# A change to a kernel

A Trainium2 kernel in raw Bass. Each change is traced through the code before it is run; then its result is given, and at the end why.

## The inputs

From the reference program:

~~~python
kernel_name = 'mk_conv_attn_hybrid_d2_conv_nchw384_r2_b14d8f'
~~~

The reference program's inputs, by name, type and shape:

~~~text
x: float32 [4, 192, 32, 32]
L0_conv_x_proj_weight: float32 [4, 38, 192]
L0_conv_dt_projs_weight: float32 [4, 192, 6]
L0_conv_dt_projs_bias: float32 [4, 192]
L0_conv_A_logs: float32 [768, 16]
L0_conv_Ds: float32 [768]
L0_conv_ln_weight: float32 [192]
L0_conv_ln_bias: float32 [192]
L1_attn_qkv_w: float32 [576, 192]
L1_attn_qkv_b: float32 [576]
L1_attn_proj_w: float32 [192, 192]
L1_attn_proj_b: float32 [192]
L1_attn_bias_table: float32 [19, 12]
L1_ffn_gate_w: float32 [192, 4]
L1_ffn_gate_b: float32 [4]
L1_ffn_w1: float32 [4, 192, 768]
L1_ffn_b1: float32 [4, 768]
L1_ffn_w2: float32 [4, 768, 192]
L1_ffn_b2: float32 [4, 192]
~~~

## The kernel

This version passes the check below. Parts that the changes do not touch are left out, as marked.

~~~python
from contextlib import ExitStack
import concourse.bass as bass
from concourse import mybir
F32 = mybir.dt.float32
BF16 = mybir.dt.bfloat16
ALU = mybir.AluOpType
ACT = mybir.ActivationFunctionType
AX = mybir.AxisListType
NB = 4
D = 192
HC = 96
HH = WW = 32
L = HH * WW
CH = 512
K = 4
N = 16
R = 6
GN_CH = 6
DD = 8
BLK = 32
NBLK = HC // BLK
SUB = BLK // DD
TILES = HC // DD
UNITS = 2 * K
# ... lines 25 to 30 left out
TAIL = D - 128
START = 1
COL_DTB, COL_DS, COL_LNW, COL_LNB, COL_Q, COL_K, COL_PB = 0, 8, 16, 18, 20, 22, 24
NCOL = 26
class Own:
    def __init__(self, eng, sem):
        self.eng, self.sem, self.n = eng, sem, 0
# ... lines 38 to 43 left out
def prepare(nc, w, s):
    with ExitStack() as ctx:
        def sb(name, shape, dt=F32):
            return ctx.enter_context(nc.sbuf_tensor(name, shape, dt))
        sems = []
        def sem(name):
            sems.append(nc.alloc_semaphore(name))
            return sems[-1]
        rows = sb("rows", [NCOL, HC])
# ... lines 53 to 71 left out
        with nc.Block() as block:
            @block.sync
            def _(sp):
                for b in range(NB):
                    sp.dma_start(s.X[:, b, :, :], w.x[b].rearrange("(f p) h w -> p f (h w)", p=HC)).then_inc(x_in[b], 16)
            @block.scalar
            def _(act):
# ... lines 79 to 84 left out
                for at, src, n in vec:
                    act.dma_start(rows[at:at + n, :], src).then_inc(rows_in, 16)
                act.dma_start(wx[:], w.wx.rearrange("k c d -> c k d")).then_inc(wx_in, 16)
                act.dma_start(a_exp[:].rearrange("p (g n) -> p g n", n=SUB),
                              w.alog.rearrange("(g d) (q n) -> (d q) g n", d=BLK, q=4)).then_inc(a_in, 16)
                act.dma_start(wdt_rows[:], w.wdt.rearrange("k (f p) r -> p (k f) r", p=HC)).then_inc(wdt_in, 16)
                act.wait_ge(a_in, 16)
                nc.scalar.activation(a_exp[:], a_exp[:], ACT.Exp).then_inc(aexp, 1)
# ... lines 93 to 103 left out
            def _(pool):
# ... lines 105 to 130 left out
                for r in range(2):
                    v = s.b_sel[:, r, :, :].rearrange("p n (d q) -> p n d q", q=4)
                    for part in range(QPART):
                        step(pool.affine_select(out=v, in_=v, compare_op=ALU.not_equal, fill=1.0,
                                                base=-(2 * N * part + N * r), pattern=[[-1, SUB], [0, BLK], [-SUB, 4]],
                                                channel_multiplier=1))
                step(pool.memset(s.state_sel[:], 0.0))
                for q in range(4):
                    m = pool.affine_select(out=s.state_sel[:], in_=s.state_sel[:], compare_op=ALU.not_equal, fill=1.0,
                                           base=-q, pattern=[[-4, BLK]], channel_multiplier=1)
                    if q < 3:
# ... lines 142 to 148 stand in the diff
                pe.wait_ge(rows_in, 6 * 16)
                pe.transpose(ps[0:HC, 0, 0:NCOL], rows[:], s.ident[0:NCOL, 0:NCOL]).then_inc(pe_small, 1)
                pe.wait_ge(wx_in, 16)
                for k in range(K):
# ... lines 153 to 175 left out
            def _(v):
# ... lines 177 to 199 left out
                v.tensor_tensor(spread[:], spread[:], mv[:, :, 1], ALU.add).then_inc(var_in, 1)
# ... lines 201 to 205 left out
                v.sem_inc(shift_ready, 1)
# ... lines 207 to 216 left out
                own(v.tensor_scalar(s.a_neg[:], a_exp[:], -1.0, None, ALU.mult))
                own.wait()
                own(v.tensor_reduce(s.d_sum[:], s.cols[:, COL_DS:COL_DS + 8].rearrange("p (k f) -> p f k", f=2),
                                    AX.X, ALU.add))
# ... lines 221 to 223 left out
def scan(nc, w, s):
    with ExitStack() as ctx:
        def sb(name, shape, dt=F32):
            return ctx.enter_context(nc.sbuf_tensor(name, shape, dt))
# ... lines 228 to 233 stand in the diff
        rows = sb("rows_bc", [3 * 2 * N, L])
        b_stack = sb("b_stack", [3 * 2 * N, 2, L], BF16)
        c_rep = sb("c_rep", [128, SUB, L])
        dt_rep = sb("dt_rep", [128, RR, L])
# ... lines 238 to 244 stand in the diff
        B_ROWS, C_ROWS, R_ROWS = slice(0, 2 * N), slice(2 * N, 4 * N), slice(4 * N, 6 * N)
        dt_in = [sem(f"dt_in{i}") for i in range(RR)]
        dtu_in = [sem(f"dtu_in{i}") for i in range(RR)]
        c_in = [sem(f"c_in{i}") for i in range(SUB)]
        decay_ready = sem("decay_ready")
        b_spread = sem("b_spread")
        dbu_ready = sem("dbu_ready")
        scan_done = sem("scan_done")
        hc_ready = sem("hc_ready")
        summed = sem("summed")
        y_taken = sem("y_taken")
# ... lines 256 to 258 left out
        dt_stored, dtu_stored, c_stored = sem("dt_stored"), sem("dtu_stored"), sem("c_stored")
        row_proj, row_taken = sem("row_proj"), sem("row_taken")
        hi_ready, rest_ready = sem("hi_ready"), sem("rest_ready")
        mid_ready, lo_ready = sem("mid_ready"), sem("lo_ready")
        xt_half = sem("xt_half")
# ... lines 264 to 283 stand in the diff
            @block.tensor
            def _(pe):
                pe.sem_inc(scan_done, S0)
                pe.sem_inc(summed, 2 + START)
                for first in (y_taken, hc_ready):
                    pe.sem_inc(first, START)
# ... lines 290 to 293 left out
                def z_side(q, b, ui):
                    if q >= 4:
                        return
                    c, h = q // 2, q % 2
                    nb, nu = unit_ahead(b, ui)
                    p, f, r, k = order(nu)
# ... lines 300 to 306 stand in the diff
                        return
                    c, h = (q - 8) // 2, q % 2
                    nb, p, m = row_step(b, ui)
# ... lines 310 to 316 stand in the diff
                        if trip == 0 and r == 0:
                            pe.wait_ge(y_taken, pair + (1 + START))
                        pe.wait_ge(hc_ready, n * TILES + (TILES + 3 * trip + 3 + START))
                    for j in range(NBLK):
                        m = pe.matmul(psY[BLK * j:BLK * j + BLK, c, :], s.state_sel[:],
                                      hs[:, h_slot(ui, 3 * trip + j), CH * c:CH * c + CH],
                                      start=(trip == (first or 0) and (r == 0 or first is not None)),
                                      stop=(trip == SUB - 1 and r == 1))
# ... lines 325 to 334 left out
                for c in range(2):
                    sum_states(-1, UNITS - 1, -1, 1, 1, c, first=1)
                with pe.Fori(0, NB, 1) as b:
                    for ui in range(UNITS):
                        n = b * UNITS + ui
                        pair = b * (UNITS // 2) + ui // 2
                        p, f, r, k = order(ui)
                        if ui in (0, 4):
                            pe.wait_ge(lo_ready, b * 2 + (p + 1))
                        for t in range(TILES):
                            nq = t // NBLK
                            for c in range(2):
# ... lines 347 to 360 stand in the diff
                                    else:
                                        sum_states(n - 1, (ui - 1) % UNITS, pair - 1, 1, t // 3 + 2, c)
                for trip in (2, 3):
                    for c in range(2):
                        sum_states(NB * UNITS - 1, UNITS - 1, NB * UNITS // 2 - 1, 1, trip, c)
            @block.scalar
            def _(act):
                def z_side(t, nu, n1):
                    p, f, r, k = order(nu)
                    if t in (1, 2):
                        c = t - 1
                        cs = slice(CH * c, CH * c + CH)
# ... lines 373 to 378 left out
                        nc.scalar.activation(soft[:, cs], psP[0:HC, c, :], ACT.Abs, bias=bias).then_inc(z_taken, 1)
                    if t == 3:
                        act.wait_ge(z_taken, n1 * 2 + 2)
                        nc.scalar.activation(soft[:], soft[:], ACT.Exp, scale=-1.0).then_inc(exp_own, 1)
                        act.wait_ge(exp_own, n1 + 1)
                        nc.scalar.activation(soft[:], soft[:], ACT.Ln, bias=s.one[0:HC, :]).then_inc(log_ready, 1)
                def row_evict(c, m):
                    act.wait_ge(row_proj, m * 2 + (c + 1))
                    nc.scalar.copy(rows[0:4 * N, CH * c:CH * c + CH], psP[0:4 * N, c, :]).then_inc(row_taken, 1)
                def row_hi(p, m):
                    act.wait_ge(row_taken, m * 2 + 2)
                    nc.scalar.copy(b_stack[B_ROWS, p, :], rows[B_ROWS, :]).then_inc(hi_ready, 1)
                def row_mid(p, m):
                    act.wait_ge(rest_ready, m + 1)
                    nc.scalar.copy(b_stack[R_ROWS, p, :], rows[R_ROWS, :]).then_inc(mid_ready, 1)
                def row_side(t, b, ui):
                    if ui in (2, 6):
                        nb, p, m = row_step(b, ui)
                        if t in (6, 7):
                            if t == 6:
                                act.wait_ge(c_stored, m * 16)
                                act.wait_ge(rest_ready, m)
                            row_evict(t - 6, m)
                        if t == 8:
                            last = b * UNITS if p else b * UNITS + 4
                            act.wait_ge(scan_done, last * (2 * TILES) + S0)
                            row_hi(p, m)
                    if ui in (3, 7) and t == 4:
                        nb, p, m = row_step(b, ui)
                        row_mid(p, m)
                def read_y(n, pair, b, ui):
                    p, f, r, k = order(ui)
                    if p == 0:
                        nc.scalar.activation(s.Y[:, b, f, :], s.X[:, b, f, :], ACT.Identity,
# ... lines 413 to 419 stand in the diff
                row_hi(0, 0)
                for t in (1, 2):
                    z_side(t, 0, 0)
                row_mid(0, 0)
                z_side(3, 0, 0)
                with act.Fori(0, NB, 1) as b:
                    for ui in range(UNITS):
                        n = b * UNITS + ui
                        p, f, r, k = order(ui)
                        for t in range(TILES):
                            nq, j = t // NBLK, t % NBLK
# ... lines 431 to 438 stand in the diff
                            if t == 7 and r == 0:
                                read_y(n - 1, b * (UNITS // 2) + ui // 2 - 1, b if ui else (b + (NB - 1)) % NB, (ui - 1) % UNITS)
                            if ui == UNITS - 1 and t in (5, 6):
# ... lines 442 to 453 stand in the diff
                    pool.sem_inc(add_begun, 1)
                    if p == 0:
                        pool.wait_ge(y_begun, b * 2 + (f + 1))
# ... lines 457 to 466 stand in the diff
                        n = b * UNITS + ui
                        p, f, r, k = order(ui)
                        nb, nu = unit_ahead(b, ui)
                        np_, nf = order(nu)[0:2]
                        for t in range(TILES):
                            nq = t // NBLK
                            if t % NBLK == 0:
                                pool.wait_ge(c_in[nq], n * 16 + 16)
# ... lines 475 to 480 stand in the diff
                                pool.wait_ge(log_ready, n + 2)
                                pool.tensor_tensor(dt[:], dt[:], soft[:], ALU.add).then_inc(dt_ready, 1)
# ... lines 483 to 489 stand in the diff
                                _nb, p, m = row_step(b, ui)
                                pool.wait_ge(hi_ready, m + 1)
                                pool.sem_inc(alone, 1)
                                pool.wait_ge(hc_ready, n * TILES + (t + 1 + TILES + START))
                                pool.tensor_tensor(rows[R_ROWS, :], rows[B_ROWS, :], b_stack[B_ROWS, p, :],
                                                   ALU.subtract).then_inc(rest_ready, 1)
                                pool.wait_ge(rest_ready, m + 1)
                                pool.sem_inc(alone, 1)
                            if ui in (3, 7) and t == 6:
                                _nb, p, m = row_step(b, ui)
                                pool.wait_ge(mid_ready, m + 1)
                                pool.sem_inc(alone, 1)
                                pool.wait_ge(hc_ready, n * TILES + (t + 1 + TILES + START))
                                pool.tensor_tensor(b_stack[C_ROWS, p, :], rows[R_ROWS, :], b_stack[R_ROWS, p, :],
                                                   ALU.subtract).then_inc(lo_ready, 1)
                                pool.wait_ge(lo_ready, m + 1)
                                pool.sem_inc(alone, 1)
                add_y(NB * UNITS - 1, NB * UNITS // 2 - 1, NB - 1, UNITS - 1)
            @block.vector
            def _(v):
                def product(n, ui, q, b):
# ... lines 511 to 521 stand in the diff
                v.wait_ge(hi_ready, 1)
                v.tensor_tensor(rows[R_ROWS, :], rows[B_ROWS, :], b_stack[B_ROWS, 0, :], ALU.subtract).then_inc(rest_ready, 1)
                v.wait_ge(mid_ready, 1)
                v.tensor_tensor(b_stack[C_ROWS, 0, :], rows[R_ROWS, :], b_stack[R_ROWS, 0, :], ALU.subtract
                                ).then_inc(lo_ready, 1)
                v.wait_ge(log_ready, 1)
                v.tensor_tensor(dt[:], dt[:], soft[:], ALU.add).then_inc(dt_ready, 1)
                v.wait_ge(dt_ready, 1)
                v.tensor_tensor(soft[:], dt[:], s.X[:, 0, 0, :], ALU.mult).then_inc(dtu_ready, 1)
                for h in range(2):
                    v.tensor_copy(xt[:, h, :].rearrange("p (w h) -> p w h", w=WW),
                                  s.X[:, 0, h, :].rearrange("p (h w) -> p w h", h=HH)).then_inc(xt_half, 1)
                with v.Fori(0, NB, 1) as b:
                    for ui in range(UNITS):
                        n = b * UNITS + ui
                        p, f, r, k = order(ui)
                        product(n, ui, 0, b)
# ... lines 539 to 545 stand in the diff
                                v.wait_ge(summed, n * SUB + (SUB + q // 6))
                            if q % 6 == 4:
# ... lines 548 to 566 stand in the diff
                    sp.dma_start(s.dt_dram[par, i], tile[:]).then_inc(done, 16)
                def spread_rows(i, par, rep, landed, ui, j):
                    src = s.dt_dram[par, i, BLK * j:BLK * j + BLK, :].unsqueeze(1).broadcast_to([BLK, 4, L])
                    sp.dma_start(rep[:, rep_slot(ui, j), :], src).then_inc(landed[rep_slot(ui, j)], 16)
                def load_dt(ui, j):
                    spread_rows(0, ui % 2, dt_rep, dt_in, ui, j)
                def load_dtu(ui, j):
# ... lines 574 to 583 stand in the diff
                store(0, 0, dt, dt_stored)
                sp.wait_ge(dtu_ready, 1)
                store(1, 0, soft, dtu_stored)
                sp.wait_ge(dt_stored, 16)
                load_dt(0, 0)
                sp.wait_ge(dtu_stored, 16)
                load_dtu(0, 0)
                for j in (1, 2):
                    load_dt(0, j)
                    load_dtu(0, j)
# ... lines 594 to 599 stand in the diff
                        nu = (ui + 1) % UNITS
# ... lines 601 to 606 stand in the diff
                            sp.wait_ge(c_stored, b * 32 + (32 if nu else 48))
                            sp.sem_inc(turn_seen, 1)
                        c_free(0)
                        load_c(nu, 0)
# ... lines 611 to 613 left out
                        sp.sem_inc(turn_seen, 1)
                        sp.wait_ge(decay_ready, n * TILES + 1)
                        load_dt(nu, 0)
                        c_free(1)
                        load_c(nu, 1)
                        if ui in (2, 6):
                            _nb, p, m = row_step(b, ui)
                            sp.wait_ge(row_taken, m * 2 + 2)
                            store_c(p)
                        for j in (1, 2):
                            sp.wait_ge(decay_ready, n * TILES + (9 + j))
# ... lines 625 to 638 stand in the diff
                    slot = rep_slot(0, j)
                    sp.wait_ge(dt_in[slot], rep_count(NB, 0, j))
                    sp.wait_ge(dtu_in[slot], rep_count(NB, 0, j))
# ... lines 642 to 647 stand in the diff
            return ctx.enter_context(nc.sbuf_tensor(tag + name, shape, dt))
        def sem(name):
            return ctx.enter_context(nc.semaphore(tag + name))
        both = sb("both", [HC, 2, CH])
# ... lines 652 to 663 left out
        with nc.Block() as block:
# ... lines 665 to 699 left out
            def _(act):
                nc.scalar.preload_act_table_set("natural_log_exp_and_others")
                for i in range(STEPS + 1):
# ... lines 703 to 709 left out
                    if i:
# ... lines 711 to 716 left out
                        nc.scalar.activation(d, d, ACT.Exp, scale=-0.5).then_inc(dev_ready, 1)
# ... lines 718 to 720 left out
            def _(pool):
                if "clear" in more:
                    more["clear"](pool)
                for i in range(STEPS + 1):
                    if i < STEPS:
                        if i >= 2:
                            pool.wait_ge(mean_ready, i - 1)
                        pool.tensor_tensor(both[:, i % 2, :], part(src, i, 0), part(src, i, 1), ALU.add).then_inc(both_ready, 1)
                    if i:
                        pool.wait_ge(squared, i)
                        q = sq[:, (i - 1) % 2, :, :]
                        pool.tensor_tensor(q[:, 0, :], q[:, 0, :], q[:, 1, :], ALU.add).then_inc(sq_ready, 1)
# ... lines 733 to 765 left out
def qkv(nc, w, s):
    with ExitStack() as ctx:
        def sb(name, shape, dt=F32):
            return ctx.enter_context(nc.sbuf_tensor(name, shape, dt))
        def sem(name):
            return ctx.enter_context(nc.semaphore(name))
# ... lines 772 to 815 left out
        with nc.Block() as block:
            @block.sync
            def _(sp):
                sp.dma_start(w_rows[:], w.qkvw.rearrange("(m p) d -> p m d", p=HC)).then_inc(w_in, 16)
                sp.dma_start(vb[:], w.qkvb[2 * D:3 * D].rearrange("(o d) -> o d", o=1).broadcast_to([128, D])).then_inc(vb_in, 16)
# ... lines 821 to 823 left out
                sp.dma_start(last_row[:], w.table[18:19, :].broadcast_to([19, HEADS])).then_inc(last_in, 16)
# ... lines 825 to 834 left out
                for i, rows in enumerate((s.first_rows, s.last_rows)):
                    for part in range(QPART):
                        sp.dma_start(rows[19 * part:19 * part + 19, :], pick[:, i, :]).then_inc(corner_in, 16)
# ... lines 838 to 845 left out
            def _(pool):
                def add_halves(c):
# ... lines 848 to 850 left out
                    pool.tensor_tensor(both[:, c % 2, :], y[:, 0, :], y[:, 1, :], ALU.add).then_inc(both_ready, 1)
                def add_squares(c):
                    pool.wait_ge(squared, c + 1)
                    q = sq[:, c % 2, :, :]
                    pool.tensor_tensor(q[:, 0, :], q[:, 0, :], q[:, 1, :], ALU.add).then_inc(sq_ready, 1)
# ... lines 856 to 925 left out
            def _(act):
# ... lines 927 to 931 left out
                def invert(c):
# ... lines 933 to 938 left out
                    nc.scalar.activation(d, d, ACT.Exp, scale=-0.5).then_inc(dev_ready, 1)
# ... lines 940 to 943 left out
                for i in range(NQ):
# ... lines 945 to 957 left out
                    nc.scalar.copy(parts[:, i % SLOTS, 0, :], val[:, i % SLOTS, :]).then_inc(hi_ready, 1)
                    if i:
                        act.wait_ge(rest_ready, i)
                        nc.scalar.copy(parts[:, (i - 1) % SLOTS, 1, :], rest[:, (i - 1) % SLOTS, :]).then_inc(mid_ready, 1)
                act.wait_ge(rest_ready, NQ)
                nc.scalar.copy(parts[:, (NQ - 1) % SLOTS, 1, :], rest[:, (NQ - 1) % SLOTS, :]).then_inc(mid_ready, 1)
# ... lines 964 to 1034 left out
def attention(nc, w, s):
    with ExitStack() as ctx:
        def sb(name, shape, dt=F32):
            return ctx.enter_context(nc.sbuf_tensor(name, shape, dt))
        def sem(name):
            return ctx.enter_context(nc.semaphore(name))
# ... lines 1041 to 1061 left out
        R = 3
# ... lines 1063 to 1099 left out
        with nc.Block() as block:
# ... lines 1101 to 1159 left out
            def _(pe):
# ... lines 1161 to 1217 left out
                def half_of(b, hg, qc, before):
                    half = b * (2 * NHG) + (2 * hg + qc)
                    nb, nhg, ni = step_ahead(b, hg, 1 + qc)
# ... lines 1221 to 1262 left out
            def _(act):
# ... lines 1264 to 1271 left out
                def invert_sums(use):
                    act.wait_ge(misc_taken, use + 1)
                    nc.scalar.activation(rec[:], rec[:], ACT.Exp, scale=-1.0).then_inc(rec_ready, 1)
                nc.scalar.preload_act_table_set("natural_log_exp_and_others")
                def half_of(b, hg, qc, before):
# ... lines 1277 to 1280 left out
                    for kt in range(KT):
                        sl = half * KT + kt
                        act.wait_ge(pv_done, sl + START)
                        for head in range(GH):
                            act.wait_ge(s2_ready, sl * GH + (head + 1))
                            bank = (((2 * hg + qc) * KT + kt) * GH + head) % R
                            nc.scalar.activation(P[:, kt % 2, head, :], ps2[:, bank, :], ACT.Exp).then_inc(exp_done, 1)
# ... lines 1288 to 1305 left out
            def _(v):
                def tile_max(i, u, slot):
                    v.wait_ge(s1_ready, i * MAXES + (u + 1))
                    v.reduce_max(mx[:, slot, u:u + 1], ps1[:, (slot * MAXES + u) % R, :], AX.X).then_inc(max_done, 1)
                def join_chunks(i, slot):
                    v.wait_ge(max_done, i * MAXES + (MAXES + R - 1))
                    v.reduce_max(top[:], mx[:, slot, :].rearrange("p (t c) -> p t c", c=2), AX.X).then_inc(top_ready, 1)
# ... lines 1313 to 1320 left out
                def add_projection(b, x):
# ... lines 1322 to 1324 left out
                    v.tensor_tensor(y, y, psM[0:HC, :], ALU.add).then_inc(misc_taken, 1)
# ... lines 1326 to 1329 left out
                def half_of(b, hg, qc, before):
                    half = b * (2 * NHG) + (2 * hg + qc)
                    nb, nhg, ni = step_ahead(b, hg, 1 + qc)
# ... lines 1333 to 1390 left out
def experts(nc, w, s):
    with ExitStack() as ctx:
        def sb(name, shape, dt=F32):
            return ctx.enter_context(nc.sbuf_tensor(name, shape, dt))
        def sem(name):
            return ctx.enter_context(nc.semaphore(name))
# ... lines 1397 to 1424 left out
        with nc.Block() as block:
            @block.sync
            def _(sp):
# ... lines 1428 to 1432 left out
                for c in range(2):
                    sp.wait_ge(stored[c], 16 * NB + START)
            @block.tensor
            def _(pe):
                pe.sem_inc(h_done, HT - 1 + START)
                pe.sem_inc(e_ready, CT + START)
                for c in range(2):
                    pe.sem_inc(stored[c], START)
                pe.sem_inc(e_taken, 1 + START)
                pe.sem_inc(summed, 1)
# ... lines 1443 to 1456 left out
                def hidden(b, c, e, n, half):
                    for i, t in enumerate(TURN):
                        pe.wait_ge(h_done, n * HT + i + START)
# ... lines 1460 to 1463 left out
                    for t in TURN:
                        rows = slice(TAIL * (t % 2), TAIL * (t % 2) + TAIL)
                        pe.matmul(psH[:, t, :], s.w1_tail[rows, e, t // 2, :], s.z_tail[rows, b, CH * c:CH * c + CH],
                                  start=False, stop=True).then_inc(h_ready, 1)
                def outputs(e, n):
                    pe.wait_ge(h_done, n * HT + (2 * HT - 1) + START)
                    for tt in range(CT):
                        pe.wait_ge(e_taken, n * CT + tt + START)
# ... lines 1472 to 1475 left out
                def turn_back(b, c, n):
                    pe.wait_ge(e_taken, n * CT + (CT + 1) + START)
                    pe.wait_ge(h_done, n * HT + (HT - 1 + HT * (2 - c)) + START)
# ... lines 1479 to 1494 left out
            def _(act):
                act.wait_ge(own, 2)
                nc.scalar.activation(pr[:], pr[:], ACT.Exp).then_inc(exp_ready, 1)
                with act.Fori(0, NB, 1) as b:
                    for c in range(2):
                        for e in range(EXPERTS):
                            n = b * (2 * EXPERTS) + (c * EXPERTS + e)
                            act.wait_ge(b1_turned, 2)
                            for i, t in enumerate(TURN):
                                act.wait_ge(h_ready, n * HT + (i + 1))
                                if i == 0:
                                    act.wait_ge(e_ready, n * CT + START)
# ... lines 1507 to 1509 left out
            def _(v):
# ... lines 1511 to 1517 left out
                for g in range(2):
                    v.tensor_scalar(logit_t[:, g, :], psH[:, g, :], gate_b[:, 0:1], None, ALU.add).then_inc(logits_taken, 1)
# ... lines 1520 to 1546 left out
                with v.Fori(0, NB, 1) as b:
                    for c in range(2):
                        for e in range(EXPERTS):
                            n = b * (2 * EXPERTS) + (c * EXPERTS + e)
                            for tt in range(CT):
                                g = gate[:, b, c, tt, e:e + 1]
                                a = acc[:, c, tt, :]
                                if e == 0:
                                    v.tensor_scalar(a, b2[:, 0, :], g, None, ALU.mult).then_inc(acc_set, 1)
                                    for x in range(1, EXPERTS):
                                        v.wait_ge(acc_set, (b * 2 + c) * (CT * EXPERTS) + (tt * EXPERTS + x))
                                        v.scalar_tensor_tensor(out=a, in0=b2[:, x, :], scalar=gate[:, b, c, tt, x:x + 1],
                                                               in1=a, op0=ALU.mult, op1=ALU.add).then_inc(acc_set, 1)
                                    v.wait_ge(acc_set, (b * 2 + c) * (CT * EXPERTS) + (tt * EXPERTS + EXPERTS))
                                else:
                                    v.wait_ge(e_taken, n * CT + (tt - CT + 2) + START)
                                v.wait_ge(e_ready, n * CT + (CT + tt + 1) + START)
                                v.scalar_tensor_tensor(out=a, in0=psE[:, tt % 2, 0:D], scalar=g, in1=a,
                                                       op0=ALU.mult, op1=ALU.add).then_inc(e_taken, 1)
                        v.wait_ge(turned, b * 2 + (c + 1))
                        v.wait_ge(stored[c], b * 16 + START)
# ... lines 1568 to 1571 left out
def program(nc, ins, out):
# ... lines 1573 to 1576 left out
    with ExitStack() as ctx:
        def sb(name, shape, dt=F32):
            return ctx.enter_context(nc.sbuf_tensor(name, shape, dt))
        s = Views()
        s.Y = sb("Y", [HC, NB, 2, L])
        s.cols = sb("cols", [HC, NCOL])
        s.ident = sb("ident", [128, 128])
        s.ident_bf = sb("ident_bf", [128, 128], BF16)
        s.average = sb("average", [HC, HC])
        s.sum_sel = sb("sum_sel", [128, 128])
        s.one = sb("one", [128, 1])
# ... lines 1588 to 1600 stand in the diff
            s.a_neg = sb2("a_neg", [128, HC])
            s.b_sel = sb2("b_sel", [3 * 2 * N, 2, SUB, 128], BF16)
            s.state_sel = sb2("state_sel", [128, BLK])
            prepare(nc, w, s)
            scan(nc, w, s)
        with ExitStack() as c2:
            def sb2(name, shape, dt=F32):
                return c2.enter_context(nc.sbuf_tensor(name, shape, dt))
            s.w_proj = sb2("w_proj", [128, 3, D])
            s.corner_q = sb2("corner_q", [QPART * 19, HEADS, 19], BF16)
# ... lines 1611 to 1621 left out
        with ExitStack() as c2:
            def sb2(name, shape, dt=F32):
                return c2.enter_context(nc.sbuf_tensor(name, shape, dt))
# ... lines 1625 to 1657 left out
~~~

## The check

Each version is built for the chip and then run in the instruction-level simulator with its race detector on. The run must end, and the outputs must be finite and agree with the reference within bounds. A version can fail by a data race, a semaphore race, a deadlock, NaN or inf, wrong values, a read of memory that it has not written, or a refusal by the build. The simulator fills memory that was never written with NaN and refuses most reads of bytes that still belong to an earlier tile.

## Change 1, to the kernel above

~~~diff
--- before.py
+++ after.py
@@ -142,7 +142,6 @@
                         step(m)
                 m.then_inc(masks, 1)
                 pool.memset(s.Y[:, NB - 1, 1, :], 0.0)
-                pool.memset(s.X[:, NB, :, :], 0.0)
             @block.tensor
             def _(pe):
                 pe.wait_ge(gp, 3)
@@ -228,6 +227,10 @@
         def sem(name):
             return ctx.enter_context(nc.semaphore(name))
         HR, DR, UR, RR = 8, 4, 4, 4
+        POOL_TILES = (9, 11)
+        MADE = len(POOL_TILES)
+        AHEAD = 4
+        SPREAD = 2 * (TILES - MADE)
         xt = sb("xt", [HC, 2, L])
         dt = sb("dt", [HC, L])
         soft = sb("soft", [HC, L])
@@ -238,7 +241,9 @@
         dtu_rep = sb("dtu_rep", [128, RR, L])
         decay = sb("decay", [128, DR, L])
         hs = sb("hs", [128, HR, L])
-        y_new = sb("y_new", [HC, L])
+        b_rep = sb("b_rep", [128, L])
+        du = sb("du", [128, MADE, L])
+        y_new = du[0:HC, 0, :]
         psU = ctx.enter_context(nc.psum_tensor("psU", [128, UR, CH], F32))
         psY = ctx.enter_context(nc.psum_tensor("psY", [128, 2, CH], F32))
         psP = ctx.enter_context(nc.psum_tensor("psP", [128, 2, CH], F32))
@@ -264,20 +269,31 @@
         dtu_begun, turn_seen = sem("dtu_begun"), sem("turn_seen")
         alone, y_added, add_begun = sem("alone"), sem("y_added"), sem("add_begun")
         y_begun = sem("y_begun")
+        b_in, du_ready, du_begun = sem("b_in"), sem("du_ready"), sem("du_begun")
         S0 = 2 * DR + START
         def order(ui):
             p, f, r = ui // 4, ui // 2 % 2, ui % 2
             return p, f, r, p + 2 * r
         def source(nb, p):
-            return (lambda h, lo, n=CH: xt[:, h, lo:lo + n]) if p else (lambda h, lo, n=CH: s.X[:, nb, h, lo:lo + n])
+            return (lambda h, lo, n=CH: xt[:, h, lo:lo + n]) if p else (lambda h, lo, n=CH: s.X[:, held(nb), h, lo:lo + n])
+        def held(nb):
+            return nb if isinstance(nb, int) else nb[0]
         def unit_ahead(b, ui):
-            return b + (ui + 1) // UNITS, (ui + 1) % UNITS
+            return ((b + 1) % NB,) if ui == UNITS - 1 else (b,), (ui + 1) % UNITS
         def row_step(b, ui):
-            return (b, 1, b * 2 + 1) if ui < 4 else (b + 1, 0, b * 2 + 2)
+            return ((b,), 1, b * 2 + 1) if ui < 4 else (((b + 1) % NB,), 0, b * 2 + 2)
+        def spread_index(q):
+            return q - 2 * sum(m < q // 2 for m in POOL_TILES)
+        def made(t):
+            return POOL_TILES.index(t) + 1
         def rep_slot(ui, j):
             return (3 * ui + j) % RR
         def rep_count(b, ui, j):
             return b * (16 * 3 * UNITS // RR) + (16 * ((3 * ui + j) // RR) + 16)
+        def decay_of(t):
+            if t in POOL_TILES:
+                return psU[:, 2 * t % UR:2 * t % UR + 2, :].rearrange("p c l -> p (c l)")
+            return decay[:, t % DR, :]
         def h_slot(ui, t):
             return (TILES * ui + t) % HR
         with nc.Block() as block:
@@ -300,7 +316,7 @@
                     if q == 0:
                         pe.wait_ge(row_taken, b * 4 + (2 if ui < 3 else 4 if ui < 7 else 6))
                         if p:
-                            pe.wait_ge(xt_half, nb * 2 + 2)
+                            pe.wait_ge(xt_half, b * 2 + 2)
                     project(psP[0:HC, c, :], s.w_dt[:, k, h, HC * f:HC * f + HC], source(nb, p)(h, CH * c), h, z_proj)
                 def row_side(q, b, ui, n):
                     if ui not in (2, 6) or not 8 <= q < 12:
@@ -310,7 +326,7 @@
                     if q == 8:
                         pe.wait_ge(z_taken, n * 2 + 4)
                         if p:
-                            pe.wait_ge(xt_half, nb * 2 + 2)
+                            pe.wait_ge(xt_half, b * 2 + 2)
                     project(psP[0:4 * N, c, :], s.w_bc[:, p, h, :], source(nb, p)(h, CH * c), h, row_proj)
                 def sum_states(n, ui, pair, r, trip, c, first=None):
                     if c == 0:
@@ -347,14 +363,15 @@
                                 q = 2 * t + c
                                 g = n * (2 * TILES) + q
                                 pos = c if r == 0 else 1 - c
-                                pe.wait_ge(scan_done, g + (S0 - UR + 1))
-                                pe.matmul(psU[:, q % UR, :], s.b_sel[:, r, nq, :],
-                                          b_stack[:, p, CH * pos:CH * pos + CH],
-                                          start=True, stop=True).then_inc(b_spread, 1)
+                                if t not in POOL_TILES:
+                                    pe.wait_ge(scan_done, g + (S0 - UR + 1))
+                                    pe.matmul(psU[:, q % UR, :], s.b_sel[:, r, nq, :],
+                                              b_stack[:, p, CH * pos:CH * pos + CH],
+                                              start=True, stop=True).then_inc(b_spread, 1)
                                 z_side(q, b, ui)
                                 row_side(q, b, ui, n)
-                                if t % 3 == 0:
-                                    if t >= 6:
+                                if t % 3 == 1:
+                                    if t >= 7:
                                         sum_states(n, ui, pair, r, t // 3 - 2, c)
                                     elif r:
                                         sum_states(n - 1, ui - 1, pair, 0, t // 3 + 2, c)
@@ -413,7 +430,7 @@
                                              scale=s.d_sum[:, f:f + 1]).then_inc(y_begun, 1)
                     act.wait_ge(summed, n * SUB + (2 * SUB + 1 + START))
                     act.wait_ge(y_added, pair + (1 + START))
-                    nc.scalar.copy(y_new[:], psY[0:HC, :, :].rearrange("p c l -> p (c l)")).then_inc(y_taken, 1)
+                    nc.scalar.copy(y_new, psY[0:HC, :, :].rearrange("p c l -> p (c l)")).then_inc(y_taken, 1)
                 nc.scalar.preload_act_table_set("natural_log_exp_and_others")
                 for c in range(2):
                     row_evict(c, 0)
@@ -431,8 +448,11 @@
                             col = (6 * k + 3 * f + j) * SUB + nq
                             if nq == 0:
                                 act.wait_ge(dt_in[rep_slot(ui, j)], rep_count(b, ui, j))
-                            act.wait_ge(scan_done, n * (2 * TILES) + (2 * t + 2 - 2 * DR + S0))
-                            nc.scalar.activation(decay[:, t % DR, :], dt_rep[:, rep_slot(ui, j), :], ACT.Exp,
+                            if t in POOL_TILES:
+                                act.wait_ge(scan_done, n * (2 * TILES) + (2 * t + 2 - UR + S0))
+                            else:
+                                act.wait_ge(scan_done, n * (2 * TILES) + (2 * t + 2 - 2 * DR + S0))
+                            nc.scalar.activation(decay_of(t), dt_rep[:, rep_slot(ui, j), :], ACT.Exp,
                                                  scale=s.a_neg[:, col:col + 1]).then_inc(decay_ready, 1)
                             z_side(t, unit_ahead(b, ui)[1], n + 1)
                             row_side(t, b, ui)
@@ -442,12 +462,20 @@
                                 h = t - 5
                                 act.wait_ge(dtu_ready, n + 1)
                                 nc.scalar.copy(xt[:, h, :].rearrange("p (w h) -> p w h", w=WW),
-                                               s.X[:, b + 1, h, :].rearrange("p (h w) -> p w h", h=HH)
+                                               s.X[:, (b + 1) % NB, h, :].rearrange("p (h w) -> p w h", h=HH)
                                                ).then_inc(xt_half, 1)
                 read_y(NB * UNITS - 1, NB * UNITS // 2 - 1, NB - 1, UNITS - 1)
             @block.gpsimd
             def _(pool):
                 pool.sem_inc(y_added, 1 + START)
+                pool.sem_inc(du_ready, START)
+                def increment(n, b, ui, t):
+                    j = t % NBLK
+                    if made(t) == 1:
+                        pool.wait_ge(b_in, n * 16 + 16)
+                    pool.wait_ge(dtu_in[rep_slot(ui, j)], rep_count(b, ui, j))
+                    pool.tensor_tensor(du[:, made(t) - 1, :], dtu_rep[:, rep_slot(ui, j), :], b_rep[:], ALU.mult
+                                       ).then_inc(du_ready, 1)
                 def add_y(n, pair, b, ui):
                     p, f, r, k = order(ui)
                     pool.wait_ge(y_taken, pair + (2 + START))
@@ -457,10 +485,10 @@
                         pool.sem_inc(add_begun, 1)
                     y = s.Y[:, b, f, :]
                     if p == 0:
-                        pool.tensor_tensor(y, y, y_new[:], ALU.add).then_inc(y_added, 1)
+                        pool.tensor_tensor(y, y, y_new, ALU.add).then_inc(y_added, 1)
                     else:
                         yt = y.rearrange("p (h w) -> p w h", h=HH)
-                        pool.tensor_tensor(yt, yt, y_new[:].rearrange("p (w h) -> p w h", w=WW), ALU.add).then_inc(y_added, 1)
+                        pool.tensor_tensor(yt, yt, y_new.rearrange("p (w h) -> p w h", w=WW), ALU.add).then_inc(y_added, 1)
                 pool.memset(hs[:], 0.0).then_inc(hc_ready, TILES)
                 with pool.Fori(0, NB, 1) as b:
                     for ui in range(UNITS):
@@ -475,6 +503,8 @@
                             pool.wait_ge(scan_done, n * (2 * TILES) + (2 * t + 2 + S0))
                             h = hs[:, h_slot(ui, t), :]
                             pool.tensor_tensor(h, h, c_rep[:, nq, :], ALU.mult).then_inc(hc_ready, 1)
+                            if t + AHEAD in POOL_TILES:
+                                increment(n, b, ui, t + AHEAD)
                             if t == 6 and r == 0:
                                 add_y(n - 1, b * (UNITS // 2) + ui // 2 - 1, b if ui else (b + (NB - 1)) % NB, (ui - 1) % UNITS)
                             if t == 3:
@@ -483,7 +513,7 @@
                             if t == 4:
                                 pool.wait_ge(dt_ready, n + 2)
                                 if np_:
-                                    pool.wait_ge(xt_half, nb * 2 + 2)
+                                    pool.wait_ge(xt_half, b * 2 + 2)
                                 pool.sem_inc(dtu_begun, 1)
                                 pool.tensor_tensor(soft[:], dt[:], source(nb, np_)(nf, 0, L), ALU.mult).then_inc(dtu_ready, 1)
                             if ui in (2, 6) and t == 8:
@@ -511,11 +541,10 @@
                     p, f, r, k = order(ui)
                     t = q // 2
                     j = t % NBLK
-                    g = n * (2 * TILES) + q
                     pos = q % 2 if r == 0 else 1 - q % 2
                     if t < NBLK and q % 2 == 0:
                         v.wait_ge(dtu_in[rep_slot(ui, j)], rep_count(b, ui, j))
-                    v.wait_ge(b_spread, g + 1)
+                    v.wait_ge(b_spread, n * SPREAD + (spread_index(q) + 1))
                     u = psU[:, q % UR, :]
                     v.tensor_tensor(u, u, dtu_rep[:, rep_slot(ui, j), CH * pos:CH * pos + CH], ALU.mult
                                     ).then_inc(dbu_ready, 1)
@@ -539,7 +568,7 @@
                         for q in range(2 * TILES):
                             t = q // 2
                             g = n * (2 * TILES) + q
-                            if q + 1 < 2 * TILES:
+                            if q + 1 < 2 * TILES and (q + 1) // 2 not in POOL_TILES:
                                 product(n, ui, q + 1, b)
                             pos = q % 2 if r == 0 else 1 - q % 2
                             if q % 6 == 0:
@@ -548,19 +577,23 @@
                                 v.wait_ge(summed, n * SUB + (SUB + q // 6 + 1))
                             if q % 2 == 0:
                                 v.wait_ge(decay_ready, n * TILES + (t + 1))
-                            v.wait_ge(dbu_ready, g + 1)
+                            if t not in POOL_TILES:
+                                v.wait_ge(dbu_ready, n * SPREAD + (spread_index(q) + 1))
+                            elif q % 2 == 0:
+                                v.wait_ge(du_ready, n * MADE + (made(t) + START))
                             if q % 2:
                                 v.wait_ge(scan_done, g + S0)
                             cs = slice(CH * pos, CH * pos + CH)
-                            h, da, du = hs[:, h_slot(ui, t), cs], decay[:, t % DR, cs], psU[:, q % UR, :]
+                            h, da = hs[:, h_slot(ui, t), cs], decay_of(t)[:, cs]
+                            db = du[:, made(t) - 1, cs] if t in POOL_TILES else psU[:, q % UR, :]
                             if r:
-                                h, da, du = h[:, ::-1], da[:, ::-1], du[:, ::-1]
+                                h, da, db = h[:, ::-1], da[:, ::-1], db[:, ::-1]
                             if q % 2 == 0:
                                 init = 0.0
                             else:
                                 at = CH - 1 if r == 0 else CH
                                 init = hs[:, h_slot(ui, t), at:at + 1]
-                            v.tensor_tensor_scan(h, da, du, init, ALU.mult, ALU.add).then_inc(scan_done, 1)
+                            v.tensor_tensor_scan(h, da, db, init, ALU.mult, ALU.add).then_inc(scan_done, 1)
             @block.sync
             def _(sp):
                 def store(i, par, tile, done):
@@ -574,10 +607,14 @@
                     spread_rows(1, ui % 2, dtu_rep, dtu_in, ui, j)
                 def load_c(ui, nq):
                     p, f, r, k = order(ui)
-                    src = s.c_dram[p].rearrange("(r q n) l -> r n q l", r=2, q=4)[r, nq]
+                    src = s.bc_dram[p, 1].rearrange("(r q n) l -> r n q l", r=2, q=4)[r, nq]
                     sp.dma_start(c_rep[:, nq, :], src.unsqueeze(0).broadcast_to([BLK, 4, L])).then_inc(c_in[nq], 16)
+                def load_b(ui):
+                    p, f, r, k = order(ui)
+                    src = s.bc_dram[p, 0].rearrange("(r q n) l -> r n q l", r=2, q=4)[r, SUB - 1]
+                    sp.dma_start(b_rep[:], src.unsqueeze(0).broadcast_to([BLK, 4, L])).then_inc(b_in, 16)
                 def store_c(p):
-                    sp.dma_start(s.c_dram[p], rows[C_ROWS, :]).then_inc(c_stored, 16)
+                    sp.dma_start(s.bc_dram[p].rearrange("i n l -> (i n) l"), rows[0:4 * N, :]).then_inc(c_stored, 16)
                 sp.wait_ge(row_taken, 2)
                 store_c(0)
                 sp.wait_ge(dt_ready, 1)
@@ -594,6 +631,7 @@
                 sp.wait_ge(c_stored, 16)
                 for nq in range(SUB):
                     load_c(0, nq)
+                load_b(0)
                 with sp.Fori(0, NB, 1) as b:
                     for ui in range(UNITS):
                         n = b * UNITS + ui
@@ -601,6 +639,13 @@
                         par = nu % 2
                         def c_free(nq):
                             sp.wait_ge(hc_ready, n * TILES + (3 * nq + 3 + TILES + START))
+                        def rep_free(t, now):
+                            if t in POOL_TILES:
+                                sp.wait_ge(du_ready, n * MADE + (made(t) - MADE * (1 - now) + START))
+                            elif now:
+                                sp.wait_ge(dbu_ready, n * SPREAD + (spread_index(2 * t + 1) + 1))
+                            else:
+                                sp.wait_ge(dbu_ready, n * SPREAD + 2)
                         sp.wait_ge(dt_ready, n + 2)
                         store(0, par, dt, dt_stored)
                         if nu in (0, 4):
@@ -625,14 +670,16 @@
                             load_dt(nu, j)
                         sp.wait_ge(dtu_stored, n * 16 + 32)
                         sp.sem_inc(turn_seen, 1)
-                        sp.wait_ge(dbu_ready, n * (2 * TILES) + 2)
+                        rep_free(11, 0)
                         load_dtu(nu, 0)
-                        sp.wait_ge(dbu_ready, n * (2 * TILES) + 20)
+                        rep_free(9, 1)
                         load_dtu(nu, 1)
                         c_free(2)
                         load_c(nu, 2)
-                        sp.wait_ge(dbu_ready, n * (2 * TILES) + 22)
+                        rep_free(10, 1)
                         load_dtu(nu, 2)
+                        sp.wait_ge(du_ready, n * MADE + (MADE + START))
+                        load_b(nu)
                         c_free(3)
                         load_c(nu, 3)
                 for j in range(NBLK):
@@ -642,6 +689,7 @@
                 for nq in range(SUB):
                     sp.wait_ge(c_in[nq], (NB * UNITS + 1) * 16)
                 sp.wait_ge(c_stored, (2 * NB + 1) * 16)
+                sp.wait_ge(b_in, (NB * UNITS + 1) * 16)
 def layer_norm(nc, s, src, dst, tag, after=None):
     with ExitStack() as ctx:
         def sb(name, shape, dt=F32):
@@ -1588,13 +1636,13 @@
         s.eps5 = sb("eps5", [128, 1])
         s.qk_dram = nc.dram_tensor("qk_parts", (NB, 2, QPART, D, L), BF16, kind="Internal").ap()
         s.dt_dram = nc.dram_tensor("dt_rows", (2, 2, HC, L), F32, kind="Internal").ap()
-        s.c_dram = nc.dram_tensor("c_rows", (2, 2 * N, L), F32, kind="Internal").ap()
+        s.bc_dram = nc.dram_tensor("bc_rows", (2, 2, 2 * N, L), F32, kind="Internal").ap()
         s.nm_dram = nc.dram_tensor("max_parts", (QPART * 32, 128), BF16, kind="Internal").ap()
         s.ext = nc.dram_tensor("table_twice", (37, HEADS), F32, kind="Internal").ap()
         with ExitStack() as c2:
             def sb2(name, shape, dt=F32):
                 return c2.enter_context(nc.sbuf_tensor(name, shape, dt))
-            s.X = sb2("X", [HC, NB + 1, 2, L])
+            s.X = sb2("X", [HC, NB, 2, L])
             s.d_sum = sb2("d_sum", [HC, 2])
             s.w_bc = sb2("w_bc", [HC, 2, 2, 4 * N])
             s.w_dt = sb2("w_dt", [HC, K, 2, D])
~~~

### Trace

1. Hunks in order.
- Hunk 1: drops the memset of `s.X[:, NB]`.
- Hunk 2: adds `POOL_TILES = (9, 11)`, `MADE` = 2, `AHEAD` = 4, `SPREAD` = 20.
- Hunk 3: adds `b_rep` and `du`; makes `y_new` a view of `du[0:HC, 0, :]`.
- Hunk 4: adds semaphores `b_in`, `du_ready`, `du_begun`, batch wrap in `unit_ahead` and `row_step`, and `decay_of`, which uses `psU` for tiles 9 and 11.
- Hunks 5 and 6: `xt_half` waits use `b`.
- Hunk 7: PE skips the B matmuls of tiles 9 and 11; sums move to `t % 3 == 1`.
- Hunks 8 to 10: ACT writes `y_new`, writes decay into PSUM, and wraps the X index.
- Hunks 11 to 14: Pool gains `increment`; `add_y` reads the `y_new` view; the `xt_half` wait uses `b`.
- Hunks 15 to 17: Vector waits are renumbered and scans take `du` and `decay_of`.
- Hunks 18 to 22: SP stores B with C in `bc_dram`, adds `load_b` and `rep_free`, and waits for `b_in` at the end.
- Hunk 23: `bc_dram` replaces `c_dram`; `s.X` shrinks to NB.

2. Space. Per partition, `b_rep` is 4096 bytes, `du` 8192, `y_new` removed 4096: +8192. `s.X` loses 2*1024*4 = 8192. Net growth in `scan` is zero.

3. X wrap. `unit_ahead(b, 7)` gives `((b + 1) % NB,)`, and `held` takes element 0. At b=3 batch 0 is read, which SP loaded. Nothing reads `s.X[:, NB]` in the printed lines. The `xt_half` waits occur only with p=1, where the step's batch is b, so `b * 2 + 2` equals the old number. Closed.

4. Renumbered counts. `spread_index`: q=17 gives 17, q=20 gives 18, q=21 gives 19, so a unit has 20 matmuls and 20 products. The first product of a unit is q=0, called before the loop. Before scan 19, `product(20)` is issued; before scan 17, the q=18 call is skipped. Every product of tile 10 is still issued once. Scan q=20 waits `dbu_ready` n*20+19. The counts agree.

5. B rows. Tiles 9 and 11 both have nq = 3 = `SUB - 1`, which is the slice `load_b` takes from `bc_dram[p, 0]`. `store_c` writes all of `rows[0:4 * N, :]`, both halves, and `load_b(0)` follows `sp.wait_ge(c_stored, 16)`. ACT's next evict waits `c_stored` m*16, so the stored B rows are also protected. Reloading waits `du_ready` n*2+2+START, after both increments of unit n. Closed.

6. Are the `dtu_rep` slots free when reloaded? For j=1 of the next unit the slot is (3ui+4)%4, that of j=0 now: tiles 0, 3, 6, 9. `rep_free(9, 1)` waits only for Pool's tile 9, made after scan 5, while product q=13 of tile 6 may be pending. SP has already waited `decay_ready` n*12+11, however, so ACT passed decay 9, which waited `scan_done` 2*9+2-4 = 16 past S0: tile 7 is scanned and tile 6's products are older on Vector. For j=0, `rep_free(11, 0)` concerns tile 11 of unit n-1 and the same waits in unit n cover tile 8. Closed.

7. Does `y_new` live in `du` slot 0 at a time when that slot is idle? `made(9)` is 1, so tile 9's increment is `du[:, 0, :]`. In Pool's loop `if t + AHEAD in POOL_TILES` fires at t=5 for tile 9 and at t=7 for tile 11. The next line, `if t == 6 and r == 0:`, calls `add_y`, which reads `y_new`. So in unit 0 Pool's order is: write `du[:, 0, :]` at t=5, then read `du[0:96, 0, :]` as `y_new` at t=6.

8. When does ACT write `y_new`? In unit 0, `if t == 7 and r == 0` calls `read_y(-1, -1, 3, 7)`. Its waits are `summed` >= -4+9+START = 5+START and `y_added` >= START, plus its program position after decay 7. `summed` starts at 2+START. Trip 1 runs before the loop, trip 2 at PE t=1 and trip 3 at t=4, reaching 5+START. PE's q=9 matmul waits scan_done S0+6 (scans 0 to 5), and trip 3 needs `hc_ready` 12+START, which Pool's `hs` memset supplies. Decay 7 waits `scan_done` S0 only. Nothing here needs Pool's t=5.

9. In the other direction, Pool at t=5 waits `scan_done` 12+S0, which needs `decay_ready` 6; ACT's copy comes after decay 7. `increment` then waits `b_in` 16 and `dtu_in` slot 0, both loaded before the loop. The wait on `log_ready` is released by ACT at its t=3. `c_in[1]` was loaded before the loop. None of these wait for the copy. `y_taken` is waited for inside `add_y`, after the increment.

10. So ACT's `nc.scalar.copy(y_new, ...)` and Pool's `tensor_tensor(du[:, made(t) - 1, :], ...)` write the same 96 partitions of slot 0 in unit 0 with no order. Both outcomes are also bad. If ACT is first, Pool overwrites y and `add_y` adds increments to Y. If ACT is last, scan 18 takes y for its increment. The scan's wait on `decay_ready` 10 puts the copy before the scan but not before or after the increment. This recurs in every unit with r=0.

11. Decay in PSUM. `2 * t % UR` is 2 for tiles 9 and 11, so slots 2 and 3. Each [128, 512] fp32 slot fills one 2 KiB bank. ACT's write of tile 9 waits until tile 7 is scanned, and of tile 11 until tile 9 is scanned. Vector's scan then has one PSUM tensor input (`da`), with `db` in SBUF; the Trainium skill's PSUM page allows at most one from PSUM. Legal. For other tiles `da` is in SBUF and `db` in PSUM, also one.

12. Who next writes slot 2 after tile 11? PE's q=2 of the following unit: it waits (n+1)*24+2+S0-3 = n*24+23+S0, meaning scan q=22 is finished. With r=0, q=22 has pos 0 and reads slot 2, so that is enough. With r=1, `pos = 1 - q % 2` makes q=22 read slot 3 and q=23 read slot 2. Is q=23 covered by something else? PE's earlier waits in the next unit are q=0 and q=1 with smaller `scan_done` values, `lo_ready` and `z_side` waits; none comes from scan 23. PE may therefore write bank 2 while scan 23 reads it, first between units 1 and 2. The Trainium skill's PSUM page says such an access by two engines on one bank and quadrant is a collision.

13. Deadlock check. Pool at t=5 needs scan 5, and Vector needs `du_ready` at q=18, after Pool's t=5. SP's `rep_free` waits look backward or to t<=7. Pool's `add_y` at t=6 needs ACT's t=7, which needs the PE sums at t=4. No cycle appears.

14. Ranking. The first fault met is the unordered pair of writes to `du` slot 0 in unit 0, present whatever the timing, since no semaphore path joins them. The PSUM bank overlap after unit 1 comes later and is of the same class. Wrong values would follow, but the race detector meets the unordered pair first. The forecast is a data race.

Verdict before the run: it fails with a data race (chance of passing: 3 in 100).

### Result

The version failed with a data race.

~~~text
RaceCondition: Single-core race (core 0)
WRITE(du) without proper synchronization with prior op WRITE(du) which is Activation instruction #44, but this WRITE is only synchronized with Activation instructions through #41.
Prior Instruction I-1558 : ACT TensorCopy wait:S[y_added]>=R[Activation_tmp_1555] out=[dt.float32@du_set:[[2048, 96], [1, 1024]]] in=[dt.float32@psY_set:[[1024, 96], [1, 1024]]]  update:S[y_taken]++1
Current Instruction I-2289 :  PL TensorTensor wait:S[dtu_in0]>=R[Pool_tmp_2286] out=[dt.float32@du_set:[[2048, 128], [1, 1024]]] in=[dt.float32@dtu_rep_set:[[4096, 128], [1, 1024]], dt.float32@b_rep_set:[[1024, 128], [1, 1024]]] op=AluOpType.mult  update:S[du_ready]++1
~~~

## Trying a fix

Step 10 found it: ACT's TensorCopy I-1558 and Pool's TensorTensor I-2289 both write `du` slot 0; Pool is synchronized only through Activation #41, not #44. Slot 1 suits `y_new`: its increment follows `add_y`. The patch also closes step 12's overlap, at q=2.

~~~diff
--- before.py
+++ after.py
@@ -244,5 +244,5 @@
         b_rep = sb("b_rep", [128, L])
         du = sb("du", [128, MADE, L])
-        y_new = du[0:HC, 0, :]
+        y_new = du[0:HC, 1, :]
         psU = ctx.enter_context(nc.psum_tensor("psU", [128, UR, CH], F32))
         psY = ctx.enter_context(nc.psum_tensor("psY", [128, 2, CH], F32))
@@ -365,5 +365,5 @@
                                 pos = c if r == 0 else 1 - c
                                 if t not in POOL_TILES:
-                                    pe.wait_ge(scan_done, g + (S0 - UR + 1))
+                                    pe.wait_ge(scan_done, g + (S0 - UR + 1 + (q == 2)))
                                     pe.matmul(psU[:, q % UR, :], s.b_sel[:, r, nq, :],
                                               b_stack[:, p, CH * pos:CH * pos + CH],
~~~

Decay 7 waits for all scans of the previous unit, so ACT's copy follows slot 1's last readers; Pool's tile 11 increment at t=7 follows `add_y` at t=6, which waited for `y_taken`. PE's q=2 now waits for scan 23, as q=3 already did, and starts satisfied at S0. No space is added and no wait cycle appears. The remaining risk is a fault that the first race hid, likely in left-out lines. Chance of passing: 82 in 100.

The patched version failed with a data race.

~~~text
RaceCondition: Single-core race (core 0)
WRITE(du) without proper synchronization with prior op READ(du) which is Pool instruction #43, but this WRITE is only synchronized with Pool instructions through #37.
Prior Instruction I-2285 :  PL TensorTensor out=[dt.float32@Y_set:R[Pool_tmp_2296][[8192, 96], [1, 32], [32, 32]]] in=[dt.float32@Y_set:R[Pool_tmp_2296][[8192, 96], [1, 32], [32, 32]], dt.float32@du_set+1024:[[2048, 96], [1, 1024]]] op=AluOpType.add  update:S[y_added]++1
Current Instruction I-2303 :  PL TensorTensor wait:S[dtu_in2]>=R[Pool_tmp_2270] out=[dt.float32@du_set+1024:[[2048, 128], [1, 1024]]] in=[dt.float32@dtu_rep_set+2048:[[4096, 128], [1, 1024]], dt.float32@b_rep_set:[[1024, 128], [1, 1024]]] op=AluOpType.mult  update:S[du_ready]++1
~~~

### A second try, on top of the first

The first race is gone; the first patch fell short, because it relied on Pool's program order. Prior I-2285 is Pool instruction #43, `add_y` reading `y_new` at `du_set+1024`. Current I-2303 is the tile 11 increment writing that slot, known to follow Pool only through #37. Its waits, `scan_done` and `dtu_in2`, say nothing of `add_y` at t=6, and the `y_taken` wait orders only ACT's copy. The write needs `add_y`'s completion, which `y_added` carries. Pool starts it at 1 + START, and the r=0 unit with pair index b * 4 + ui // 2 has made one more `add_y` than that index, since unit 0 also calls it. So the count is b * 4 + ui // 2 + 2 + START. Slot 0 has no such reader now, so only `made(t) == MADE` with even `ui` needs the wait.

~~~diff
--- before.py
+++ after.py
@@ -474,4 +474,6 @@
                     if made(t) == 1:
                         pool.wait_ge(b_in, n * 16 + 16)
+                    if made(t) == MADE and ui % 2 == 0:
+                        pool.wait_ge(y_added, b * (UNITS // 2) + (ui // 2 + 2 + START))
                     pool.wait_ge(dtu_in[rep_slot(ui, j)], rep_count(b, ui, j))
                     pool.tensor_tensor(du[:, made(t) - 1, :], dtu_rep[:, rep_slot(ui, j), :], b_rep[:], ALU.mult
~~~

In unit 0 the wait is for 2 + START, which the first `add_y` supplies; each later r=0 unit raises both sides by one. The counted `add_y` is already issued on Pool before the wait, so no deadlock can follow, and later increments of `y_added` come from Pool after it. No space changes. The remaining risk is another same-engine or buffer hazard that these races hid, or one in a left-out line. Chance of passing: 80 in 100.

The patched version passed the check.

The run confirms that both races on `du` are gone. The move to slot 1 cures the first and keeps the change. The added `y_added` wait gives the check the completion it asks for in the second; `add_y` at t=6 before the increment at t=7 was not enough for the check. The patch was not run on a chip. The q=2 edit was in both runs, but no run tested it alone. It also makes q=2 wait for scan 23 after an r=0 unit, where scan 23 reads slot 3 and the wait is not needed. The first forecast looked to left-out lines; the fault it left stood in printed ones.

## Why change 1 failed

The rule, from the first message, is that two writes of the same bytes need an ordering. In the earlier passing kernel `y_new` was its own buffer, so no increment could meet it. By the code a chip would be harmed: either y or the increment is lost (not run).

The second rule, from the second message, is that the check wants a completion wait or an explicit drain between a compute instruction's read and a later one's write of the same bytes even on one engine, here Pool. Both operands start at partition 0, so each Q7 core reads and then writes its own partitions. By that reading a chip would not meet the second race, and the `y_added` wait only quiets the check there (inferred, not run).

The trace in hindsight. The forecast was right. Steps 7 to 10 decided it, and the first result confirms them.

- Step 1, "Hunk 23": the diff has 22 hunks, so its later numbering is off by one.
- Step 8, "Decay 7 waits `scan_done` S0 only": in unit 0 it waits for 2*7+2-8+S0 = 8+S0, scans 0 to 7. These do not need Pool's t=5, so the step's conclusion stands.
- Step 13, "`rep_free` waits look backward or to t<=7": `rep_free(10, 1)` waits for `dbu_ready` n*20+20, the product of q=21, issued before scan 20. No cycle follows.
- Steps 6 and 13, "scan 5": Pool at t=5 waits for `scan_done` 12+S0, which is tile 5's scans, q=10 and q=11. Steps 8 and 10 number scans by q. The conclusions stand.

Step 12's fault recounts correctly: q=2 waits for n*24+23+S0, and with r=1 scan 23 still reads slot 2. No run showed it. Its claim about PE's other waits rests partly on left-out lines. In the patched version q=2 waits for n*24+24+S0, which includes scan 23.

To carry over. When a temporary is made a view of a slot in another buffer, place the slot's own writer against the temporary's write and its last read in each engine's order, and look for a wait that separates them, also where reader and writer share an engine. Where scans run in reverse, recount which PSUM bank the last one reads against the next matmul's wait.
